# A change to a kernel

A Trainium2 kernel in raw Bass for eight cores. Each change is traced through the code before it is run; then its result is given, and at the end why.

## The inputs

From the reference program:

~~~python
kernel_name = 'mk_lm_tower_d2_tok_ids256_r4_a35104'
~~~

The reference program's inputs, by name, type and shape, before any split over the cores:

~~~text
x: int32 [16, 512]
itok_BS_0_255: int32 [16, 512]
itok_BS_0_511: int32 [16, 512]
itok_BS_0_127: int32 [16, 512]
itok_BS_0_63: int32 [16, 512]
itok_BS_0_3: int32 [16, 512]
L0_tok_E_et: float32 [64, 16]
L0_tok_E_fc: float32 [64, 16]
L0_tok_E_sc: float32 [128, 16]
L0_tok_E_of: float32 [128, 16]
L0_tok_E_tt: float32 [64, 16]
L0_tok_E_rc: float32 [4, 16]
L0_tok_W: float32 [64, 96]
L0_tok_b: float32 [64]
L0_tok_gamma: float32 [64]
L0_tok_beta: float32 [64]
L0_attn_fwd_log_real: float32 [64]
L0_attn_fwd_imag: float32 [64]
L0_attn_fwd_log_Delta: float32 [64]
L0_attn_fwd_B_real: float32 [64, 64]
L0_attn_fwd_B_imag: float32 [64, 64]
L0_attn_fwd_C_real: float32 [64, 64]
L0_attn_fwd_C_imag: float32 [64, 64]
L0_attn_fwd_D: float32 [64]
L0_attn_bwd_log_real: float32 [64]
L0_attn_bwd_imag: float32 [64]
L0_attn_bwd_log_Delta: float32 [64]
L0_attn_bwd_B_real: float32 [64, 64]
L0_attn_bwd_B_imag: float32 [64, 64]
L0_attn_bwd_C_real: float32 [64, 64]
L0_attn_bwd_C_imag: float32 [64, 64]
L0_attn_bwd_D: float32 [64]
L0_ffn_Wq_pk: float32 [64, 512]
L0_ffn_pk_keys: float32 [2, 64, 8, 32]
L0_ffn_Wq: float32 [64, 512]
L0_ffn_keys_table: float32 [32768, 64]
L0_ffn_values_table: float32 [32768, 64]
L0_ffn_Wo: float32 [512, 64]
L1_attn_qkv_w: float32 [64, 192]
L1_attn_qkv_b: float32 [192]
L1_attn_proj_w: float32 [64, 64]
L1_attn_proj_b: float32 [64]
L1_ffn_router_w: float32 [8, 64]
L1_ffn_w1: float32 [8, 64, 64]
L1_ffn_b1: float32 [8, 64]
L1_ffn_w2: float32 [8, 64, 64]
L1_ffn_b2: float32 [8, 64]
~~~

## The kernel

This version passes the check below. Parts that the changes do not touch are left out, as marked.

~~~python
from contextlib import ExitStack
import numpy as np
import concourse.bass as bass
from concourse import mybir
F32 = mybir.dt.float32
F32R = mybir.dt.float32r
F16 = mybir.dt.float16
BF16 = mybir.dt.bfloat16
I32 = mybir.dt.int32
ALU = mybir.AluOpType
ACT = mybir.ActivationFunctionType
AX = mybir.AxisListType
P = 128
CORES = 8
BATCH, S, D = 16, 512, 64
B = BATCH // CORES
TT = S // P
NT = B * TT
# ... lines 19 to 24 left out
H = 8
DK = 32
NK = 64
JT = NK * NK // P
TOPK = 16
SHIFT = 44.0
CAP = 2 * SHIFT
# ... lines 32 to 35 left out
W = 64
# ... lines 37 to 40 left out
class Chain:
    def __init__(self, eng, sem, base=0):
        self.eng, self.sem, self.base, self.n = eng, sem, base, 0
    def add(self, ins):
        ins.then_inc(self.sem, 1)
        self.n += 1
        return self.base + self.n
    def after(self, count):
        self.eng.wait_ge(self.sem, count)
    def wait(self):
        self.after(self.base + self.n)
    def link(self, ins):
        self.add(ins)
        self.wait()
def warm_up(nc, k, n, out=7):
    for _ in range(n):
        nc.tensor.matmul(k["bank"][out][:, 0:P], k["ident"][:], k["ident"][:], start=True, stop=True)
def half_table(mem, i):
    tiles, at = slice(i * JT // 2, (i + 1) * JT // 2), slice(splits(i * JT // 2), splits((i + 1) * JT // 2))
# ... lines 60 to 62 left out
def measure(nc, k, ch, g, to):
    norm, V = k["norm"], nc.vector
# ... lines 65 to 71 left out
    at = slice(g * TT, (g + 1) * TT)
    V.tensor_scalar(norm["var"][:, at], norm["mean_var"][:, at, 1], EPS, None, ALU.add).then_inc(norm["measured"], 1)
    ch.link(V.tensor_tensor(to[:, at, :], k["h"][:, at, :], bcast(norm["mean_var"][:, at, 0:1], [P, TT, D]), ALU.subtract))
def deviate(nc, k, act, turn, g):
    norm, at = k["norm"], slice(g * TT, (g + 1) * TT)
    act.wait_ge(norm["measured"], B * turn + g + 1)
    nc.scalar.activation(norm["std"][:, at], norm["var"][:, at], ACT.Sqrt).then_inc(norm["rooted"], 1)
def normalise(nc, k, e, ch, turn, g, to):
    norm, V, at = k["norm"], nc.vector, slice(g * TT, (g + 1) * TT)
    e.wait_ge(norm["rooted"], B * turn + g + 1)
    ch.link(V.reciprocal(norm["scale"][:, at], norm["std"][:, at]))
    return V.tensor_tensor(to[:, at, :], to[:, at, :], bcast(norm["scale"][:, at].unsqueeze(2), [P, TT, D]), ALU.mult)
def bcast(ap, shape):
    return ap.broadcast_to(shape)
def program(nc, io, out):
    with ExitStack() as ctx:
        def sb(name, shape, dt=F32, scope=ctx):
            return scope.enter_context(nc.sbuf_tensor(name, shape, dt))
        bank = [ctx.enter_context(nc.psum_tensor(f"bank{i}", [P, 512], F32)) for i in range(8)]
# ... lines 91 to 119 left out
        with ExitStack() as mem:
            k["mem"] = {
                "xt": sb("k_xt", [P, B * S], F32R, scope=mem),
                "keyhigh": sb("k_keyhigh", [P, H, 2 * NK], F32R, scope=mem),
                "keylow": sb("k_keylow", [D, H, 2 * NK], F32R, scope=mem),
# ... lines 125 to 134 left out
                "loaded": [mem.enter_context(nc.semaphore(f"k_table{i}")) for i in range(2)],
            }
            with ExitStack() as ssm:
                k["ssm"] = {
# ... lines 139 to 144 left out
                    "keyw": sb("keyw", [D, H, 2 * NK], scope=ssm),
# ... lines 146 to 154 left out
def front(nc, io, k):
    bank, ssm, mem, h, ident = k["bank"], k["ssm"], k["mem"], k["h"], k["ident"]
    COL, ROWTAB, INW, EMBED, KEYS = bank[0], bank[1], bank[2], bank[3:3 + B], bank[6:8]
    ANGLES = FINE + S // FINE
    POOL_HOT, ACT_HOT = (0, 1), (2, 3)
    with ExitStack() as c:
        def sb(name, shape, dt=F32):
            return c.enter_context(nc.sbuf_tensor(name, shape, dt))
# ... lines 163 to 193 left out
        keys = sb("keys", [DK, 2 * H, NK])
# ... lines 195 to 198 left out
        ones_ready, sums_ready, mean_ready, tern_ready, rowtab_ready, pieced, hot_pool, hot_act, off_ready, z_ready, z_copied = (
            sem(x) for x in ("ones", "sums", "mean", "tern", "rowtab", "pieced", "hotpool", "hotact", "off", "z", "copied"))
        rates, decays, radius, angles, sines, unit, inverse, coeff, g_ready, inw_ready, inw_copied = (
            sem(x) for x in ("rates", "decays", "radius", "angles", "sines", "unit", "inverse", "coeff", "g", "inw", "inwcopied"))
        merged, copied, masks, dve, pch, thigh = (
            sem(x) for x in ("merged", "keycopied", "masks", "dve", "pch", "thigh"))
# ... lines 205 to 209 left out
        def fine(f):
            return bcast(trig[:, f, :, 0:FINE].unsqueeze(2), SHAPE)
        def coarse(f):
            return bcast(trig[:, f, :, FINE:].unsqueeze(3), SHAPE)
# ... lines 214 to 218 left out
        def _(sp):
# ... lines 220 to 223 left out
            for chn, parts in VOCAB.items():
                for which, first, n in parts:
                    sp.dma_start(ids[first:first + n, chn], bcast(io[f"id{which}"].unsqueeze(0), [n, B, S])).then_inc(ids_in, 16)
            for dst, src in ((wt[EMB:EMB + 1, :], io["w_bias"]), (tab[:], io["tables_t"])):
                sp.dma_start(dst, src).then_inc(tables_in, 16)
            for dst, src in ((ident[:], io["ident"]), (bx[:], io["ssm_b"]), (cx[:], io["ssm_c"]), (dx[:], io["ssm_d"]),
                             (sgn[:], io["sign_half"]), (ssm["gamma_beta"][:], io["gamma_beta"])):
                sp.dma_start(dst, src).then_inc(ssm_in, 16)
            for dst, src in ((wpk[:], io["wq_pk_t"]), (keys[:], io["pk_keys_t"])):
                sp.dma_start(dst, src).then_inc(keys_in, 16)
            for dst, src in ((mem["sel"][:], io["pair_sel"]), (mem["ident16"][:], io["ident16"]), (ssm["wq"][:], io["wq"]),
                             (mem["wo"][:], io["wo"]), (selz32[:], io["tile_sel"]), (causal[:], io["causal"])):
                sp.dma_start(dst, src).then_inc(consts_in, 16)
            tail = k["tail"]
            for dst, src in ((ssm["w2in"], "w2"), (tail["vmask"], "half_rows"), (tail["wqk"], "w_qk"),
                             (tail["wv"], "w_v"), (tail["wp"], "w_p"), (tail["hmask"], "head_rows"),
                             (tail["router"], "router_t"), (tail["w1"], "w1")):
                sp.dma_start(dst[:], io[src]).then_inc(tail["loaded"], 16)
# ... lines 242 to 245 left out
        def _(act):
            A = nc.scalar
            act.wait_ge(rates_in, 16)
            A.activation(v(LR), prm[:, :, 0], ACT.Exp).then_inc(rates, 1)
            A.activation(v(DEL), prm[:, :, 2], ACT.Exp).then_inc(rates, 1)
            act.wait_ge(decays, 2)
            A.activation(v(R), v(AD), ACT.Exp).then_inc(radius, 1)
            A.activation(ssm["decay"][:], v(AD), ACT.Exp).then_inc(radius, 1)
            act.wait_ge(ids_in, 7 * 16)
            for i, chn in enumerate(ACT_HOT):
                n = ROWS[chn]
                A.activation(off[0:n, i], ids[0:n, chn].rearrange("p b t -> p (b t)"), ACT.Abs, bias=rowid[0:n, chn:chn + 1],
                             scale=-1.0).then_inc(off_ready, 1)
                act.wait_ge(off_ready, i + 1)
                A.activation(hot[0:n, chn].rearrange("p b t -> p (b t)"), off[0:n, i], ACT.Relu, bias=1.0, scale=-1.0).then_inc(hot_act, 1)
            act.wait_ge(angles, 1)
            A.activation(trig[:].rearrange("p f d n -> p (f d n)"), ang[:].rearrange("p f d n -> p (f d n)"), ACT.Sin).then_inc(sines, 1)
            for b in range(B):
                act.wait_ge(z_ready, b + 1)
                A.activation(h[:, b * TT:(b + 1) * TT, :], EMBED[b][:, 0:TT * D].rearrange("p (t d) -> p t d", t=TT),
# ... lines 266 to 273 stand in the diff
            raw, high, _ = first_table(0)
            A.activation(high, raw, ACT.Copy).then_inc(thigh, 1)
            act.wait_ge(inw_ready, 1)
            A.activation(ssm["inw"][:], INW[0:D, :].rearrange("p (d j s) -> p d j s", d=2, j=2), ACT.Copy).then_inc(inw_copied, 1)
            for b in range(B):
                deviate(nc, k, act, AFFINE, b)
        @block.tensor
        def _(pe):
# ... lines 282 to 303 left out
            for i in range(2 * H):
                last = T_.matmul(KEYS[i // H][0:D, (i % H) * NK:(i % H + 1) * NK], wpk[:, i, :], keys[:, i, :],
# ... lines 306 to 314 left out
        def _(pool):
            G = nc.gpsimd
            ch = Chain(pool, pch)
            def tt(o, a, b, op):
                return ch.add(G.tensor_tensor(o, a, b, op))
            def ts(o, a, s1, s2, op0, op1=None):
                return ch.add(G.tensor_scalar(o, a, s1, s2, op0, op1) if op1 is not None else G.tensor_scalar(o, a, s1, s2, op0))
            G.memset(ones[:], 1.0).then_inc(ones_ready, 1)
            pool.wait_ge(ids_in, 7 * 16)
            for chn in POOL_HOT:
                n = ROWS[chn]
                G.tensor_scalar(hot[0:n, chn].rearrange("p b t -> p (b t)"), ids[0:n, chn].rearrange("p b t -> p (b t)"),
                                rowid[0:n, chn:chn + 1], None, ALU.is_equal).then_inc(hot_pool, 1)
            pool.wait_ge(consts_in, 6 * 16)
            G.tensor_copy(mem["cmask"][:], causal[:]).then_inc(masks, 1)
            G.tensor_copy(mem["selz"][:], selz32[:]).then_inc(masks, 1)
            pool.wait_ge(ssm_in, 6 * 16)
            G.tensor_copy(k["identb"][:], ident[:]).then_inc(masks, 1)
            pool.wait_ge(inverse, 1)
# ... lines 334 to 350 left out
            tt(v(CR), v(T0), v(T1), ALU.subtract)
            tt(v(CI), v(T), v(U), ALU.add)
            ch.wait()
            G.tensor_scalar(v(SCI), v(CI), sgn[:, 0:1], None, ALU.mult).then_inc(coeff, 1)
            G.tensor_scalar(v(SCR), v(CR), sgn[:, 0:1], None, ALU.mult).then_inc(coeff, 1)
            outer2 = ids[:, 0:2].bitcast(F32)
            pool.wait_ge(hot_pool, len(POOL_HOT))
            ch.add(G.tensor_tensor(grid(outer2[:, 0]), coarse(0), fine(1), ALU.mult))
            ch.link(G.tensor_tensor(grid(outer2[:, 1]), coarse(1), fine(0), ALU.mult))
            ch.add(G.tensor_tensor(ssm["sin"][:], outer2[:, 0], outer2[:, 1], ALU.add))
            raw, high, low = first_table(0)
            pool.wait_ge(thigh, 1)
            ch.add(G.tensor_tensor(low, raw, high.bitcast(F32), ALU.subtract))
        @block.vector
        def _(e):
            ch = Chain(e, dve)
# ... lines 367 to 369 left out
            def tt(o, a, b, op):
                ch.link(V.tensor_tensor(o, a, b, op))
            def ts(o, a, s1, s2, op0, op1=None):
                ch.link(V.tensor_scalar(o, a, s1, s2, op0, op1) if op1 is not None else V.tensor_scalar(o, a, s1, s2, op0))
            def stt(o, a, s1, b, op0, op1):
                ch.link(V.scalar_tensor_tensor(o, a, s1, b, op0, op1))
# ... lines 376 to 380 left out
            ch.link(V.reciprocal(colsum[:, 3:4], colsum[:, 2:3]))
# ... lines 382 to 386 left out
            tt(tern[:], tern[:], wt[0:EMB, :], ALU.subtract)
# ... lines 388 to 394 left out
            tt(v(U), v(T), v(BD), ALU.subtract)
            tt(v(BHI), v(T), v(U), ALU.subtract)
            tt(v(BLO), v(BD), v(BHI), ALU.subtract)
            e.wait_ge(multiples_in, 16)
            many = bcast(multiple[:].unsqueeze(1), [P, 2, ANGLES])
            ch.add(V.tensor_tensor(kh[:], many, bcast(v(BHI).unsqueeze(2), [P, 2, ANGLES]), ALU.mult))
            tt(kl[:], many, bcast(v(BLO).unsqueeze(2), [P, 2, ANGLES]), ALU.mult)
# ... lines 402 to 415 left out
            ch.link(V.tensor_copy(rowtab[:], ROWTAB[:, 0:4 * D].rearrange("p (c d) -> p c d", c=4)))
            for i, (src, dst) in enumerate(((rowtab[:], left[:, 0]), (left[:, 0], left[:, 1]), (left[:, 1], None))):
                V.tensor_copy(tabp[:, :, i, :], src).then_inc(pieced, 1)
                e.wait_ge(pieced, 2 * i + 1)
                if dst is not None:
                    V.tensor_tensor(dst, src, tabp[:, :, i, :], ALU.subtract).then_inc(pieced, 1)
# ... lines 422 to 426 left out
            V.reciprocal(v(DEN), v(DEN)).then_inc(inverse, 1)
# ... lines 428 to 431 left out
            V.tensor_tensor(trig[:], trig[:], bcast(norm[:].unsqueeze(1), [P, 2, 2, ANGLES]), ALU.mult).then_inc(unit, 1)
# ... lines 433 to 444 left out
            tt(ssm["cos"][:], outer[:, 0], outer[:, 1], ALU.subtract)
# ... lines 446 to 456 left out
            for i, op in enumerate((ALU.mult, ALU.add)):
                ch.wait()
                for b in range(B):
                    at = h[:, b * TT:(b + 1) * TT, :]
                    ch.add(V.tensor_tensor(at, at, bcast(ssm["gamma_beta"][:, i:i + 1, :], [P, TT, D]), op))
# ... lines 462 to 466 left out
def split_biases(nc, rows, b2, left, low, ch):
    G = nc.gpsimd
    ch.link(G.tensor_copy(rows[0:1, :], b2[:]))
    ch.link(G.tensor_tensor(left[:, 0], b2[:], rows[0:1, :], ALU.subtract))
    ch.link(G.tensor_copy(low[:], left[:, 0]))
    ch.link(G.tensor_tensor(left[:, 1], left[:, 0], low[:], ALU.subtract))
    ch.link(G.tensor_copy(rows[32:33, :], low[:]))
    ch.link(G.tensor_copy(rows[64:65, :], left[:, 1]))
def ssm_layer(nc, io, k):
    bank, h, ssm = k["bank"], k["h"], k["ssm"]
    with ExitStack() as c:
        def sb(name, shape, dt=F32):
            return c.enter_context(nc.sbuf_tensor(f"s_{name}", shape, dt))
# ... lines 480 to 486 left out
        both = sb("both", [P, 2, S])
# ... lines 488 to 496 left out
        def _(pe):
# ... lines 498 to 501 left out
            def inputs(g, j):
                pe.wait_ge(xs_ready, g + 1)
                for d in (1, 0):
                    for half in range(2):
                        pe.wait_ge(u_used, g * 4 + 2 * (1 - d) + half + 1)
                        nc.tensor.matmul(bank[1 + 2 * d + half][:], ssm["inw"][:, d, half, :], xs[:, j, :],
# ... lines 508 to 540 left out
        def _(act):
            def copy(g, j):
                act.wait_ge(turned_t, g + 1)
                nc.scalar.activation(xs[:, j, :], bank[0][0:D, :], ACT.Copy).then_inc(xs_ready, 1)
# ... lines 545 to 547 left out
            for half in range(2):
                rows = slice(half * D, (half + 1) * D)
                nc.scalar.activation(mem["keyhigh"][rows], ssm["keyw"][:], ACT.Copy).then_inc(highs, 1)
                nc.scalar.activation(mem["wqhigh"][rows], ssm["wq"][:], ACT.Copy).then_inc(highs, 1)
            raw, high, _ = half_table(mem, 1)
            nc.scalar.activation(high, raw, ACT.Copy).then_inc(highs, 1)
# ... lines 554 to 559 left out
        def _(pool):
            ch = Chain(pool, weights)
            tail = k["tail"]
            pool.wait_ge(tail["loaded"], TAIL_LOADS * 16)
            ch.add(nc.gpsimd.tensor_tensor(tail["w2"][:], bcast(ssm["w2in"][:].unsqueeze(2), [P, EXPERTS // 2, 2, D]),
                                           bcast(tail["vmask"][:].unsqueeze(1).unsqueeze(3), [P, EXPERTS // 2, 2, D]), ALU.mult))
            for g in range(B):
# ... lines 567 to 569 left out
                for half, table in enumerate(("cos", "sin")):
                    nc.gpsimd.tensor_tensor(back[:, g, 1, half, :], state[:, g, 1, :], along(table, 1), ALU.mult).then_inc(backed, 1)
            mem = k["mem"]
            raw, high, low = half_table(mem, 1)
            pool.wait_ge(highs, 5)
            for low, raw, high in ((mem["keylow"][:], ssm["keyw"][:], mem["keyhigh"][0:D]),
                                   (mem["wqlow"][:], ssm["wq"][:], mem["wqhigh"][0:D]), (low, raw, high)):
                ch.add(nc.gpsimd.tensor_tensor(low, raw, high.bitcast(F32), ALU.subtract))
        @block.vector
        def _(e):
            V = nc.vector
            ch = Chain(e, dve)
            e.sem_inc(u_used, 4)
            V.tensor_tensor(pair[:], k["ident"][:, 0:D], k["ident"][:, D:P], ALU.add).then_inc(pair_ready, 1)
            for g in range(B):
                for d in (1, 0):
                    for half, table in enumerate(("cos", "sin")):
                        e.wait_ge(u_ready, 4 * g + 2 * (1 - d) + half + 1)
                        if g and d and half == 0:
                            e.wait_ge(sums, g)
                        V.tensor_tensor(part[:, d, half, :], bank[1 + 2 * d + half][:], along(table, d),
# ... lines 591 to 594 left out
                V.tensor_tensor_scan(state[:, g, 0, :], bcast(ssm["decay"][:, 0:1], [P, S]), turned[:, 0, :], 0.0,
                                     ALU.mult, ALU.add).then_inc(scanned, 1)
                e.wait_ge(sums, g + 1)
                V.tensor_tensor_scan(state[:, g, 1, ::-1], bcast(ssm["decay"][:, 1:2], [P, S]), turned[:, 1, ::-1], 0.0,
                                     ALU.mult, ALU.add).then_inc(scanned, 1)
                e.wait_ge(scanned, 2 * g + 1)
                for half, table in enumerate(("cos", "sin")):
                    V.tensor_tensor(back[:, g, 0, half, :], state[:, g, 0, :], along(table, 0), ALU.mult).then_inc(backed_v, 1)
# ... lines 603 to 610 left out
def candidates():
    runs, at, a = [], 0, 0
    while a < TOPK:
        n = TOPK // (a + 1)
        m = sum(1 for x in range(a, TOPK) if TOPK // (x + 1) == n)
# ... lines 616 to 623 left out
def memory_turns(nc, io, k, t):
    bank, h, ident = k["bank"], k["h"], k["ident"]
    Z = bank[0:4]
    KV, SC, X, Y = bank[4:8]
    SC16, Y16 = SC[:].bitcast(F16), Y[:].bitcast(BF16)
    RUNS, NCAND = candidates()
    CANDS = len(RUNS) + 1
    N = H * B
# ... lines 632 to 639 left out
    with ExitStack() as c:
        def sb(name, shape, dt=F32):
            return c.enter_context(nc.sbuf_tensor(f"k_{name}", shape, dt))
        def sem(name):
            return c.enter_context(nc.semaphore(f"k_{name}"))
        table, thigh, tlow, sel, ident16 = t["table"], t["thigh"], t["tlow"], t["sel"], t["ident16"]
        cmask, selz, identb = t["cmask"], t["selz"], k["identb"]
        halves = sb("halves", [P, TT, 5, 2, NK // 2], F16)
        pieces = sb("pieces", [P, 2, 4, S], F16)
        ew = sb("ew", [P, 4, S])
# ... lines 650 to 656 stand in the diff
        cand = sb("cand", [P, TT, NCAND])
# ... lines 658 to 665 stand in the diff
        zleft = sb("zleft", [P, 2, TT])
        zp = sb("zp", [P, 2, 3, TT], BF16)
        zr = sb("zr", [3 * TT, P], BF16)
        ks = sb("ks", [P, S])
        qs = sb("qs", [P, B, S])
        vp = sb("vp", [P, TT, D])
        pr = sb("pr", [P, 2, S])
        pt = sb("pt", [P, S])
        peak = sb("peak", [P, TT])
# ... lines 675 to 681 stand in the diff
        block = c.enter_context(nc.Block())
        def VP(m):
            return Y if m < N - 1 else X
        def order(m, it):
            return it if m < N - 1 else TT - 1 - it
        def places(m, it):
            if m < N - 1:
                return X, Y, Y, pr[:, it % 2], pt[:]
            return Z[it], (KV, SC)[it % 2], (X, Y)[it % 2], ew[:, it], wt[:, it]
# ... lines 691 to 703 left out
        def table_parts(hd, q):
            at = slice(splits(4 * q), splits(4 * q + 4))
# ... lines 706 to 708 left out
        def _(sp):
# ... lines 710 to 712 left out
                             io["table"][:, hd * JT * P:(hd + 1) * JT * P]).then_inc(t["loaded"][hd % 2], 16)
        @block.gpsimd
        def _(pool):
            G = nc.gpsimd
            def combine(n):
                pool.wait_ge(s["ranked"], 2 * TT * (n + 1))
                G.tensor_tensor(under[:], best[:], bcast(best[:, :, :, 0:1], [P, 2, TT, TOPK]), ALU.subtract).then_inc(s["cands"], 1)
                pool.wait_ge(s["cands"], CANDS * n + 1)
                for a, m, cnt, at in RUNS:
# ... lines 722 to 736 stand in the diff
        def _(pe):
            T = nc.tensor
            def scores(n, i):
                x, low, b = i // 2, i % 2, n % B
                if n and i == 0:
                    pe.wait_ge(s["pieces"], 2 * n)
                to, at = SC[:, x * P:(x + 1) * P], slice(b * S + x * P, b * S + (x + 1) * P)
                if low:
                    last = T.matmul(to, t["xt"][0:D, at], t["keylow"][:, n // B, :], start=False, stop=True)
                else:
                    T.matmul(to, t["xt"][:, at], t["keyhigh"][:, n // B, :], start=True, stop=False)
                if i == 2 * TT - 1:
# ... lines 749 to 755 stand in the diff
                    for x in range(TT):
                        at = bb * S + x * P
                        last = T.transpose(SC16[:, at:at + P], halves[:, x, 2 * r + bb:2 * r + bb + 2].rearrange("p b q k -> p (b q k)"), ident16[:])
                last.then_inc(s["abturned"], 1)
            def pair_scores(g):
                n, jp = tile_at(g)
                if jp % (JT // 2) == 0:
                    pe.wait_ge(s["pieces"], 2 * n + 2 * jp // JT + 1)
# ... lines 764 to 767 left out
            def product(g, part):
# ... lines 769 to 785 left out
                elif part == 1 and split(jp):
                    T.matmul(KV[:], tlow[:, hd % 2, at, :], whigh[:, r, :], start=False, stop=False)
                elif part == 2 and split(jp):
                    pe.wait_ge(s["wlow"], split_before(g) + 1)
                    T.matmul(KV[:], thigh[:, hd % 2, at, :], wlow[:, r, :], start=False, stop=end).then_inc(s["product"], 1)
            def query(n):
# ... lines 792 to 794 left out
                at = slice(b * S, (b + 1) * S)
# ... lines 796 to 798 left out
            def zinv_row(m):
                pe.wait_ge(s["zpieces"], m + 1)
                if m:
                    pe.wait_ge(s["added"], 4 * m)
                T.transpose(Y16[0:3 * TT, 0:P], zp[:, m % 2].rearrange("p a t -> p (a t)"), identb[:]).then_inc(s["zrow"], 1)
# ... lines 804 to 819 left out
            def sim(m, it):
# ... lines 821 to 823 left out
                rows = slice(hd % 2 * D, (hd % 2 + 1) * D)
# ... lines 825 to 827 left out
                to = places(m, it)[0]
                if 0 < 4 * m + i and m < N - 1:
                    pe.wait_ge(s["prob"], 4 * m + i)
                if it:
                    T.matmul(to[:, 0:w - P], qs[rows, b, it * P:w], ks[rows, 0:w - P], start=True, stop=True)
                T.matmul(to[:, w - P:w], qs[rows, b, it * P:w], ks[rows, w - P:w], start=True, stop=False)
                T.matmul(to[:, w - P:w], identb[:], cmask[:], start=False, stop=True).then_inc(s["sim"], 1)
            def prob_turn(m, it):
                i = order(m, it)
                _, to, _, prob, _ = places(m, it)
# ... lines 838 to 840 left out
                elif it == 0:
# ... lines 842 to 845 left out
                for x in range(it + 1):
                    last = T.transpose(to[:, x * P:(x + 1) * P], prob[:, x * P:(x + 1) * P], ident[:])
                last.then_inc(s["probt"], 1)
            def att_out(m, it, x):
                i = order(m, it)
                _, _, to, _, turned = places(m, it)
# ... lines 852 to 857 left out
                last = T.matmul(to[:, 0:D], turned[:, x * P:(x + 1) * P], vp[:, x, :], start=(x == 0), stop=(x == it))
                if x == it:
                    last.then_inc(s["attout"], 1)
            for b in range(B):
                for x in range(TT):
                    last = T.transpose(Z[b][0:D, x * P:(x + 1) * P], k["normal"][:, b * TT + x, :], ident[:])
                last.then_inc(s["xturned"], 1)
            pe.wait_ge(s["xlow"], 1)
            for i in range(2 * TT):
                scores(0, i)
            warm_up(nc, k, 37)
            pe.wait_ge(s["xlow"], B)
# ... lines 870 to 873 left out
            for i in range(2 * TT):
                scores(1, i)
            for n in range(N):
                m, ahead = n - 1, n + 1 < N
                for jp in range(JT):
# ... lines 879 to 894 left out
                    for i in range(4):
                        if SCORES_AT <= jp < SCORES_AT + 2 and n + 2 < N:
                            scores(n + 2, 4 * (jp - SCORES_AT) + i)
# ... lines 898 to 920 left out
                if it < TT - 1:
                    for x in range(it + 2):
                        att_out(N - 1, it + 1, x)
            att_out(N - 1, 0, 0)
            warm_up(nc, k, 8, out=4)
        @block.scalar
        def _(act):
            A = nc.scalar
# ... lines 929 to 936 stand in the diff
            def high(n):
# ... lines 938 to 945 stand in the diff
            def exps(g):
                act.wait_ge(s["zready"], g + 1)
                if g >= 4:
                    act.wait_ge(s["weight"], g - 3)
                A.activation(ew[:, g % 4, :], Z[g % 4][:], ACT.Exp).then_inc(s["exp"], 1)
            def high_weights(g):
                act.wait_ge(s["weight"], g + 1)
                A.activation(whigh[:, g % RING, :], wt[:, g % RING, :], ACT.Copy).then_inc(s["whigh"], 1)
            def copy_query(n):
                act.wait_ge(s["qready"], n // B // 2 * B + n % B + 1)
                A.activation(qs[:, n % B, :], X[:], ACT.Copy, scale=D ** -0.5).then_inc(s["qcopy"], 1)
            def copy_kv(m):
# ... lines 958 to 960 left out
                A.activation(kvs[:], KV[:], ACT.Copy).then_inc(s["kvcopy"], 1)
            def zr_copy(m):
                act.wait_ge(s["zrow"], m + 1)
                A.activation(zr[:], Y16[0:3 * TT, 0:P], ACT.Copy).then_inc(s["zrcopy"], 1)
            def att_exp(m, it):
# ... lines 966 to 968 left out
                sims, _, _, prob, _ = places(m, it)
                if 4 * m + i > 1 and m < N - 1:
                    act.wait_ge(s["probt"], 4 * m + max(i - 1, 0))
                A.activation(prob[:, 0:w], sims[:, 0:w], ACT.Exp, bias=peak[:, it:it + 1],
                             accum_out=rsum[:, it:it + 1]).then_inc(s["prob"], 1)
            def att_copy(m, it):
# ... lines 975 to 977 left out
                _, probt, _, _, turned = places(m, it)
                if 4 * m + i and m < N - 1:
                    act.wait_ge(s["attout"], 4 * m + i)
                A.activation(turned[:, 0:w], probt[:, 0:w], ACT.Copy).then_inc(s["ptcopy"], 1)
            for b in range(B):
                act.wait_ge(s["xturned"], b + 1)
                A.activation(t["xt"][0:D, b * S:(b + 1) * S], Z[b][0:D, :], ACT.Copy).then_inc(s["xhigh"], 1)
# ... lines 985 to 1031 left out
        def _(e):
            V = nc.vector
            ch = Chain(e, s["dve"])
            def table_high(hd, q):
                raw, high, _ = table_parts(hd, q)
# ... lines 1037 to 1040 left out
                V.tensor_copy(high, raw).then_inc(s["thigh"], 1)
            def table_low(hd, q):
                raw, high, low = table_parts(hd, q)
                e.wait_ge(s["thigh"], (hd - 1) * QUADS + q + 1)
                V.tensor_tensor(low, raw, high.bitcast(F32), ALU.subtract).then_inc(s["tlow"], 1)
            done = {}
            def rank_top(n, x):
                if x == 0:
                    e.wait_ge(s["sscopy"], n + 1)
# ... lines 1050 to 1060 stand in the diff
                    V.max(best[:, a, x, 8:16], rest[:, x, a, :]).then_inc(s["ranked"], 1)
            def select_top(n, x):
                if x == 0:
                    e.wait_ge(s["cands"], CANDS * (n + 1))
                    if n:
                        e.wait_ge(s["tops"], n)
                done["ftop", x] = ch.add(V.max(final[:, x, 0:8], cand[:, x, :]))
            def select_drop(n, x):
                ch.after(done["ftop", x])
# ... lines 1070 to 1132 stand in the diff
                    e.wait_ge(s["product"], g - RING + 1)
                V.scalar_tensor_tensor(wt[:, g % RING, :], Z[g % 4][:], -SHIFT, ew[:, g % 4, :], ALU.is_ge,
                                       ALU.mult).then_inc(s["weight"], 1)
            def high_weights(g):
                e.wait_ge(s["weight"], g + 1)
                V.tensor_copy(whigh[:, g % RING, :], wt[:, g % RING, :]).then_inc(s["vhigh"], 1)
            def scale_keys(m):
                e.wait_ge(s["kvcopy"], m + 1)
                e.wait_ge(s["zbcast"], m + 1)
                rows = slice(m // B % 2 * D, (m // B % 2 + 1) * D)
                V.tensor_tensor(ks[rows, :], Y[0:D, :], kvs[D:P, :], ALU.mult).then_inc(s["kready"], 1)
            def scale_values(m):
                e.wait_ge(s["vproj"], m + 1)
                V.tensor_tensor(vp[:], VP(m)[:, 0:TT * D].rearrange("p (t d) -> p t d", t=TT),
                                bcast(zi[:, m % 2, :].unsqueeze(2), [P, TT, D]), ALU.mult).then_inc(s["vready"], 1)
# ... lines 1148 to 1151 left out
                V.tensor_reduce(peak[:, it:it + 1], places(m, it)[0][:, 0:w], AX.X, ALU.max, negate=True).then_inc(s["peaked"], 1)
            def att_add(m, it):
                i = order(m, it)
                e.wait_ge(s["prob"], 4 * m + i + 1)
                ch.add(V.reciprocal(rinv[:, it:it + 1], rsum[:, it:it + 1]))
                e.wait_ge(s["attout"], 4 * m + i + 1)
                ch.wait()
                at = h[:, m % B * TT + it, :]
                V.scalar_tensor_tensor(at, places(m, it)[2][:, 0:D], rinv[:, it:it + 1], at, ALU.mult, ALU.add).then_inc(s["added"], 1)
# ... lines 1161 to 1172 stand in the diff
                V.tensor_tensor(t["xt"][D:P, at], Z[b][0:D, :], t["xt"][0:D, at].bitcast(F32), ALU.subtract).then_inc(s["xlow"], 1)
            for at in sorted(STEPS):
                for step, i in STEPS[at]:
                    step(0, i)
            weights(0)
            for n in range(N):
                m, ahead = n - 1, n + 1 < N
                for jp in range(JT):
                    if m >= 0:
# ... lines 1182 to 1190 left out
                    if ahead:
                        for step, i in STEPS.get(jp, ()):
# ... lines 1193 to 1214 left out
def window_attention(nc, io, k):
    bank, h, ident = k["bank"], k["h"], k["ident"]
# ... lines 1217 to 1219 left out
    with ExitStack() as c:
        def sb(name, shape, dt=F32):
            return c.enter_context(nc.sbuf_tensor(f"w_{name}", shape, dt))
# ... lines 1223 to 1236 left out
        low = sb("low", [P, 2, H, W])
# ... lines 1238 to 1241 left out
        ones, turned, xs_ready, qk_ready, q_ready, k_ready, kblk_ready, v_ready, vblk_ready, scored, \
            lowered, exped, pturned, pt_ready, o_ready, o_scaled, oturned, ot_ready, projected, added, dve = (
                sem(x) for x in ("ones", "turned", "xs", "qk", "q", "k", "kblk", "v", "vblk", "scored",
                                 "lowered", "exped", "pturned", "pt", "o", "oscaled", "oturned", "ot", "proj", "added",
# ... lines 1246 to 1250 left out
        def _(sp):
            sp.dma_start(b2[:], io["b2"]).then_inc(b2_in, 16)
        @block.tensor
        def _(pe):
# ... lines 1255 to 1274 left out
            def scores(g, j, x):
# ... lines 1276 to 1278 left out
                pe.wait_ge(lowered, 4 * g + x + 1)
                last = T.matmul((S0, S1)[x % 2][:], q[:, j, x, :], kblk[:, j, x].rearrange("p h t -> p (h t)"), start=True, stop=True)
                last.then_inc(scored, 1)
            def turn_probs(g, x):
                pe.wait_ge(exped, 4 * g + x + 3)
                pe.wait_ge(pt_ready, 4 * g + x + 1)
                for pair in range(H // 2):
                    s = slice(pair * P, (pair + 1) * P)
# ... lines 1287 to 1327 left out
            scores(0, 0, 0)
            scores(0, 0, 1)
            queries_keys(1)
            scores(0, 0, 2)
            turn_probs(0, 0)
            for i in range(B * TT):
# ... lines 1334 to 1336 left out
                if i + 3 < B * TT:
                    scores((i + 3) // TT, (i + 3) // TT, (i + 3) % TT)
# ... lines 1339 to 1352 left out
        def _(act):
            A = nc.scalar
            def copy_in(g):
                act.wait_ge(turned, g + 1)
                A.activation(xs2[0:D, g], bcast(XT[0:D, :].rearrange("p (w t) -> p w t", w=NW).unsqueeze(2), [D, NW, 2, W]),
                             ACT.Copy).then_inc(xs_ready, 1)
            def copy_qk(g, j):
# ... lines 1360 to 1364 left out
                for a in range(2):
                    A.activation(kk[a * D:(a + 1) * D], v[D:P, :, a, :], ACT.Copy).then_inc(k_ready, 1)
                for a in range(2):
                    A.activation(q[a * D:(a + 1) * D, j, :, a * W:(a + 1) * W], v[0:D, :, a, :], ACT.Copy,
                                 scale=HD ** -0.5).then_inc(q_ready, 1)
            def exp(g, x):
                act.wait_ge(lowered, 4 * g + x + 3)
                A.activation(ex[:, x % 2, :], low[:, x % 2].rearrange("p h t -> p (h t)"), ACT.Exp).then_inc(exped, 1)
            def copy_probs(g, x):
                act.wait_ge(pturned, 4 * g + x + 1)
                A.activation(pt[:, x % 2, :], (PT0, PT1)[x % 2][:], ACT.Copy).then_inc(pt_ready, 1)
            def copy_out(g):
# ... lines 1377 to 1379 left out
                A.activation(raw[:], OUT[g % 2][:], ACT.Copy).then_inc(raw_ready, 1)
            def copy_turned(g):
# ... lines 1382 to 1384 left out
                A.activation(ot[0:D, :], TAIL[0:D, :], ACT.Copy).then_inc(ot_ready, 1)
# ... lines 1386 to 1407 left out
        def _(pool):
            G = nc.gpsimd
            def key_blocks(g, j):
                pool.wait_ge(k_ready, 2 * g + 2)
                for x in range(TT):
                    G.tensor_tensor(kblk[:, j, x], bcast(kk[:, x].unsqueeze(1), [P, H, W]),
                                    bcast(hmask[:].unsqueeze(2), [P, H, W]), ALU.mult).then_inc(kblk_ready, 1)
            for g in range(B):
                G.memset(xs2[D:D + 1, g], 1.0).then_inc(ones, 1)
                pool.wait_ge(ones, g + 1)
            G.memset(q[:], 0.0).then_inc(zeroed, 1)
            pool.wait_ge(zeroed, 1)
            G.memset(ot[D:D + 1, :], 1.0).then_inc(ones, 1)
# ... lines 1421 to 1424 left out
            G.memset(k["tail"]["one"][:], 1.0).then_inc(ones, 1)
            pool.wait_ge(ones, B + 2)
            G.memset(k["tail"]["b2rows"][:], 0.0).then_inc(ones, 1)
# ... lines 1428 to 1430 left out
        def _(e):
            V = nc.vector
            ch = Chain(e, dve)
            def lower(g, x):
# ... lines 1435 to 1438 left out
                V.tensor_tensor(low[:, x % 2], s, bcast(mx[:, x % 2, :].unsqueeze(2), [P, H, W]), ALU.subtract).then_inc(lowered, 1)
            def value_blocks(g, j):
                e.wait_ge(v_ready, g + 1)
                V.tensor_tensor(vblk[:, j, :, :, 0:HD], VAL[g][:].rearrange("p (n a d) -> p n a d", a=2, d=HD),
                                bcast(vmask[:].unsqueeze(1).unsqueeze(3), [P, NW * H // 2, 2, HD]), ALU.mult).then_inc(vblk_ready, 1)
            def scale(g):
# ... lines 1445 to 1449 left out
                V.tensor_tensor(o[:].rearrange("p x (h d) -> p x h d", h=H), out[:, :, :, 0:HD],
                                bcast(rs[:].unsqueeze(3), [P, TT, H, HD]), ALU.mult).then_inc(o_scaled, 1)
            def add(g):
                at = slice(g * TT, (g + 1) * TT)
                e.wait_ge(projected, g + 1)
                V.tensor_tensor(h[:, at, :], h[:, at, :], TAIL[:, 0:TT * D].rearrange("p (x d) -> p x d", x=TT),
                                ALU.add).then_inc(added, 1)
            e.sem_inc(lowered, 2)
# ... lines 1458 to 1481 left out
def experts(nc, k, out):
    bank, h, ident = k["bank"], k["h"], k["ident"]
    XT, LG, HID, OUT = bank[0:2], bank[2], bank[3:5], bank[5:7]
    E, PAIRS = EXPERTS, EXPERTS // 2
    with ExitStack() as c:
        def sb(name, shape, dt=F32):
            return c.enter_context(nc.sbuf_tensor(f"e_{name}", shape, dt))
# ... lines 1489 to 1494 left out
        low = sb("low", [P, NT, E])
# ... lines 1496 to 1498 left out
        top = sb("top", [P, NT, 8])
        rest = sb("rest", [P, NT, E])
# ... lines 1501 to 1504 left out
        stored, ones, turned, xs_ready, routed, lowered, exped, hid_ready, gelued, out_ready, out_used, \
            summed, added, dve, skipped = (
                sem(x) for x in ("stored", "ones", "turned", "xs", "routed", "lowered", "exped", "hid",
# ... lines 1508 to 1512 left out
        def _(sp):
            to = out.rearrange("(t p) d -> p t d", p=P)
            for g in range(B):
                sp.wait_ge(added, g + 1)
                sp.dma_start(to[:, rows(g), :], h[:, rows(g), :]).then_inc(stored, 16)
            sp.wait_ge(stored, 16 * B)
        @block.tensor
        def _(pe):
# ... lines 1521 to 1563 left out
        def _(act):
            A = nc.scalar
            for g in range(B):
                act.wait_ge(turned, g + 1)
                A.activation(xs[0:D, g, :], XT[g][0:D, :], ACT.Copy).then_inc(xs_ready, 1)
            act.wait_ge(lowered, 1)
            A.activation(ex[:], low[:], ACT.Exp).then_inc(exped, 1)
            for i in range(B * PAIRS):
                act.wait_ge(hid_ready, i + 1)
                A.activation(hid[:, i // PAIRS, i % PAIRS, :], HID[i % 2][:], ACT.Gelu).then_inc(gelued, 1)
        @block.gpsimd
        def _(pool):
            G = nc.gpsimd
            G.memset(xs[D:D + 1], 1.0).then_inc(ones, 1)
            pool.wait_ge(ones, 1)
            G.tensor_tensor(h[:], h[:], k["normal"][:], ALU.add).then_inc(skipped, 1)
        @block.vector
        def _(e):
            V = nc.vector
            ch = Chain(e, dve)
            def choose():
                scores = LG[:, 0:NT * E].rearrange("p (x e) -> p x e", x=NT)
                e.wait_ge(routed, B)
                ch.link(V.tensor_reduce(mx[:], scores, AX.X, ALU.max))
                V.tensor_tensor(low[:], scores, bcast(mx[:].unsqueeze(2), [P, NT, E]), ALU.subtract).then_inc(lowered, 1)
# ... lines 1589 to 1604 left out
            def weigh(x):
# ... lines 1606 to 1608 left out
                V.tensor_tensor(weighed[:, x % 2], OUT[x % 2][:].rearrange("p (e d) -> p e d", e=E),
                                bcast(comb[:, x, :].unsqueeze(2), [P, E, D]), ALU.mult).then_inc(out_used, 1)
# ... lines 1611 to 1643 left out
    ssm = [{n: f[f"L0_attn_{d}_{n}"] for n in ("log_real", "imag", "log_Delta", "B_real", "B_imag", "C_real", "C_imag", "D")}
           for d in ("fwd", "bwd")]
# ... lines 1646 to 1697 left out
~~~

## The check

Each version is built for the chip and then run in the instruction-level simulator with its race detector on. The run must end, and the outputs must be finite and agree with the reference within bounds. A version can fail by a data race, a semaphore race, a deadlock, NaN or inf, wrong values, a read of memory that it has not written, or a refusal by the build. The simulator fills memory that was never written with NaN and refuses most reads of bytes that still belong to an earlier tile.

## Change 1, to the kernel above

~~~diff
--- before.py
+++ after.py
@@ -266,8 +266,8 @@
                              ACT.Copy).then_inc(z_copied, 1)
             act.wait_ge(merged, 1)
             for half in range(2):
-                A.activation(ssm["keyw"][:, :, half * NK:(half + 1) * NK],
-                             KEYS[half][0:D, :].rearrange("p (h n) -> p h n", h=H), ACT.Copy).then_inc(copied, 1)
+                A.activation(ssm["keyw"][:].rearrange("p h (b a n) -> p h b a n", b=2, a=2)[:, :, :, half, :],
+                             KEYS[half][0:D, :].rearrange("p (h b n) -> p h b n", h=H, b=2), ACT.Copy).then_inc(copied, 1)
             for b in range(B):
                 deviate(nc, k, act, EMBEDDING, b)
             act.wait_ge(mem["loaded"][0], 16)
@@ -650,7 +650,7 @@
         wt = sb("w", [P, RING, S])
         whigh = sb("whigh", [P, RING, S], F32R)
         wlow = sb("wlow", [P, RING, S], F32R)
-        ss = sb("ss", [P, TT, 2, NK])
+        ss = sb("ss", [P, TT, 2, 2, NK // 2])
         rest = sb("rest", [P, TT, 2, NK])
         best = sb("best", [P, 2, TT, TOPK])
         under = sb("under", [P, 2, TT, TOPK])
@@ -658,8 +658,8 @@
         crest = sb("crest", [P, TT, NCAND])
         final = sb("final", [P, TT, TOPK])
         junk = sb("junk", [P, 2, TT, TOPK])
-        sm = sb("sm", [P, 2, TT])
-        ab = sb("ab", [P, TT, 5, NK // 2])
+        sm = sb("sm", [P, TT])
+        shift = sb("shift", [P, TT, 2, 2])
         zsum = sb("zsum", [P, TT])
         zi = sb("zi", [P, 2, TT])
         kvs = sb("kvs", [P, S])
@@ -675,7 +675,7 @@
         rsum = sb("rsum", [P, TT])
         rinv = sb("rinv", [P, TT])
         s = {x: sem(x) for x in (
-            "xturned", "xhigh", "xlow", "zpieces", "scores", "sscopy", "ranked", "cands", "offsets",
+            "xturned", "xhigh", "xlow", "zpieces", "zinv", "finals", "pool", "scores", "sscopy", "ranked", "cands", "offsets",
             "tops", "zexp", "abready", "abturned", "hi", "lo", "pieces", "zready", "exp", "weight", "whigh", "vhigh", "wlow", "thigh",
             "tlow", "product", "kvcopy", "qready", "qcopy", "zrow", "zrcopy", "zbcast", "kready", "vproj", "vready",
             "sim", "peaked", "prob", "probt", "ptcopy", "attout", "added", "dve")}
@@ -722,15 +722,42 @@
                     o = cand[:, :, at:at + m * cnt].rearrange("p t (m c) -> p t m c", m=m)
                     G.tensor_tensor(o, bcast(under[:, 0, :, a:a + m].unsqueeze(3), [P, TT, m, cnt]),
                                     bcast(under[:, 1, :, 0:cnt].unsqueeze(2), [P, TT, m, cnt]), ALU.add).then_inc(s["cands"], 1)
+            pch = Chain(pool, s["pool"])
+            def offsets(n):
+                pool.wait_ge(s["finals"], TT * (n + 1))
+                pch.link(G.tensor_scalar(sm[:], final[:, :, TOPK - 1], -(1.0 + 2.0 ** -20), 2.0 ** -16, ALU.mult, ALU.add))
+                if n:
+                    pool.wait_ge(s["abready"], n)
+                    pool.wait_ge(s["zexp"], n)
+                G.tensor_scalar(shift[:, :, :, 1], bcast(sm[:].unsqueeze(2), [P, TT, 2]), CAP, -SHIFT, ALU.min, ALU.add).then_inc(s["offsets"], 1)
+                pool.wait_ge(s["offsets"], n + 1)
+                G.tensor_tensor(junk[:, 0], final[:], bcast(shift[:, :, 0, 1:2], [P, TT, TOPK]), ALU.add).then_inc(s["tops"], 1)
+            def inverse_pieces(n):
+                j = n % 2
+                pool.wait_ge(s["zinv"], n + 1)
+                if n >= 2:
+                    pool.wait_ge(s["zrow"], n - 1)
+                pch.link(G.tensor_copy(zp[:, j, 0], zi[:, j, :]))
+                pch.link(G.tensor_tensor(zleft[:, 0], zi[:, j, :], zp[:, j, 0], ALU.subtract))
+                pch.link(G.tensor_copy(zp[:, j, 1], zleft[:, 0]))
+                pch.link(G.tensor_tensor(zleft[:, 1], zleft[:, 0], zp[:, j, 1], ALU.subtract))
+                G.tensor_copy(zp[:, j, 2], zleft[:, 1]).then_inc(s["zpieces"], 1)
             def low_weights(g):
                 high_ready(pool, g)
                 r = g % RING
                 G.tensor_tensor(wlow[:, r, :], wt[:, r, :], whigh[:, r, :].bitcast(F32), ALU.subtract).then_inc(s["wlow"], 1)
             combine(0)
+            offsets(0)
+            inverse_pieces(0)
             for n in range(N):
                 for jp in range(JT):
-                    if jp == 9 and n + 1 < N:
-                        combine(n + 1)
+                    if n + 1 < N:
+                        if jp == 9:
+                            combine(n + 1)
+                        if jp == 19:
+                            offsets(n + 1)
+                        if jp == 27:
+                            inverse_pieces(n + 1)
                     if split(jp):
                         low_weights(n * JT + jp)
         @block.tensor
@@ -749,7 +776,7 @@
                     last.then_inc(s["scores"], 1)
             def turn_pieces(n, r):
                 if r == 0:
-                    pe.wait_ge(s["lo"], n + 1)
+                    pe.wait_ge(s["lo"], 2 * n + 2)
                 else:
                     pe.wait_ge(s["pieces"], 2 * n + 1)
                 for bb in range(2):
@@ -929,8 +956,8 @@
             def copy_scores(n):
                 act.wait_ge(s["scores"], n + 1)
                 if n:
-                    act.wait_ge(s["abready"], n)
-                A.activation(ss[:].rearrange("p t a k -> p (t a k)"), SC[:], ACT.Copy).then_inc(s["sscopy"], 1)
+                    act.wait_ge(s["ranked"], 2 * TT * n)
+                A.activation(ss[:].rearrange("p t b a k -> p (t b a k)"), SC[:], ACT.Copy).then_inc(s["sscopy"], 1)
             def sums(n):
                 act.wait_ge(s["tops"], n + 1)
                 A.activation(junk[:, 1], junk[:, 0], ACT.Exp).then_inc(s["zexp"], 1)
@@ -938,8 +965,9 @@
                 act.wait_ge(s["abready"], n + 1)
                 if n:
                     act.wait_ge(s["abturned"], 2 * n)
-                A.activation(halves[:].rearrange("p t b q k -> p (t b) q k")[:, :, 0, :],
-                             ab[:].rearrange("p t b k -> p (t b) k"), ACT.Copy).then_inc(s["hi"], 1)
+                src = SC[:].rearrange("p (t b k) -> p t b k", t=TT, b=4)
+                A.activation(halves[:, :, 0:4, 0, :], src, ACT.Copy).then_inc(s["hi"], 1)
+                A.activation(halves[:, :, 4, 0, :], src[:, :, 0, :], ACT.Copy).then_inc(s["hi"], 1)
             def copy_pieces(n, r):
                 act.wait_ge(s["abturned"], 2 * n + r + 1)
                 A.activation(pieces[:, n % 2, 2 * r:2 * r + 2, :].rearrange("p b t -> p (b t)"), SC16, ACT.Copy).then_inc(s["pieces"], 1)
@@ -1050,11 +1078,11 @@
                     if n:
                         e.wait_ge(s["cands"], CANDS * n)
                 for a in range(2):
-                    done["top", x] = ch.add(V.max(best[:, a, x, 0:8], ss[:, x, a, :]))
+                    done["top", x] = ch.add(V.max(best[:, a, x, 0:8], ss[:, x, :, a, :]))
             def rank_drop(n, x):
                 ch.after(done["top", x])
                 for a in range(2):
-                    done["drop", x] = ch.add(V.match_replace(rest[:, x, a, :], best[:, a, x, 0:8], ss[:, x, a, :], -3e38))
+                    done["drop", x] = ch.add(V.match_replace(rest[:, x, a, :].rearrange("p (b k) -> p b k", b=2), best[:, a, x, 0:8], ss[:, x, :, a, :], -3e38))
             def rank_next(n, x):
                 ch.after(done["drop", x])
                 for a in range(2):
@@ -1070,63 +1098,30 @@
                 done["fdrop", x] = ch.add(V.match_replace(crest[:, x, :], final[:, x, 0:8], cand[:, x, :], -3e38))
             def select_next(n, x):
                 ch.after(done["fdrop", x])
-                done["final"] = ch.add(V.max(final[:, x, 8:16], crest[:, x, :]))
-            def offset(n, _):
-                ch.after(done["final"])
-                done["sm"] = ch.add(V.tensor_scalar(sm[:, 0, :], final[:, :, TOPK - 1], -(1.0 + 2.0 ** -20), 2.0 ** -16,
-                                                    ALU.mult, ALU.add))
-            def offset_cap(n, _):
-                ch.after(done["sm"])
-                V.tensor_scalar(sm[:, 1, :], sm[:, 0, :], CAP, -SHIFT, ALU.min, ALU.add).then_inc(s["offsets"], 1)
-            def shift_tops(n, _):
-                e.wait_ge(s["offsets"], n + 1)
-                V.tensor_tensor(junk[:, 0], final[:], bcast(sm[:, 1, :].unsqueeze(2), [P, TT, TOPK]),
-                                ALU.add).then_inc(s["tops"], 1)
+                V.max(final[:, x, 8:16], crest[:, x, :]).then_inc(s["finals"], 1)
             def sum_tops(n, _):
                 e.wait_ge(s["zexp"], n + 1)
                 done["zsum"] = ch.add(V.tensor_reduce(zsum[:], junk[:, 1], AX.X, ALU.add))
-            def lowered(n, i):
-                k2 = NK // 2
-                if i == 0:
+            def lowered(n, a):
+                if a == 0:
                     e.wait_ge(s["ranked"], 2 * TT * (n + 1))
-                    if n:
-                        e.wait_ge(s["hi"], n)
-                a, out, src = ((0, ab[:, :, 0:3:2, :], ss[:, :, 0, :]), (0, ab[:, :, 4:5, :], ss[:, :, 0, 0:k2]),
-                               (1, ab[:, :, 1:4:2, :], ss[:, :, 1, :]))[i]
-                m = out.shape[2]
-                done["ab"] = ch.add(V.tensor_tensor(out, src.rearrange("p t (b k) -> p t b k", b=m),
-                                                    bcast(best[:, a, :, 0:1].unsqueeze(3), [P, TT, m, k2]), ALU.subtract))
-            def shifted(n, _):
+                to = SC[:].rearrange("p (t b a k) -> p t b a k", t=TT, b=2, a=2)[:, :, :, a, :]
+                done["ab"] = ch.add(V.tensor_tensor(to, to, bcast(best[:, a, :, 0:1].unsqueeze(3), [P, TT, 2, NK // 2]), ALU.subtract))
+            def bounded(n, _):
                 ch.after(done["ab"])
                 e.wait_ge(s["offsets"], n + 1)
-                done["ab"] = ch.add(V.tensor_tensor(ab[:, :, 1:4:2, :], ab[:, :, 1:4:2, :],
-                                                    bcast(sm[:, 1, :].unsqueeze(2).unsqueeze(3), [P, TT, 2, NK // 2]), ALU.add))
-            def bounded(n, _):
-                ch.after(done["ab"])
-                V.tensor_scalar(ab[:], ab[:], -30000.0, None, ALU.max).then_inc(s["abready"], 1)
-            def zinv(n, i):
-                j = n % 2
-                if i == 0:
-                    ch.after(done["zsum"])
-                else:
-                    ch.after(done["z"])
-                if i == 0:
-                    done["z"] = ch.add(V.reciprocal(zi[:, j, :], zsum[:]))
-                elif i == 1:
-                    done["z"] = ch.add(V.tensor_copy(zp[:, j, 0], zi[:, j, :]))
-                elif i == 2:
-                    done["z"] = ch.add(V.tensor_tensor(zleft[:, 0], zi[:, j, :], zp[:, j, 0], ALU.subtract))
-                elif i == 3:
-                    done["z"] = ch.add(V.tensor_copy(zp[:, j, 1], zleft[:, 0]))
-                elif i == 4:
-                    done["z"] = ch.add(V.tensor_tensor(zleft[:, 1], zleft[:, 0], zp[:, j, 1], ALU.subtract))
-                else:
-                    V.tensor_copy(zp[:, j, 2], zleft[:, 1]).then_inc(s["zpieces"], 1)
-            def low(n, _):
-                e.wait_ge(s["hi"], n + 1)
-                v = halves[:].rearrange("p t b q k -> p (t b) q k")
-                V.tensor_tensor(v[:, :, 1, :], ab[:].rearrange("p t b k -> p (t b) k"), v[:, :, 0, :],
-                                ALU.subtract).then_inc(s["lo"], 1)
+                to = SC[:].rearrange("p (n k) -> p n k", k=NK // 2)
+                V.scalar_tensor_tensor(to, to, -30000.0,
+                                       bcast(shift[:].rearrange("p t b a -> p (t b a)").unsqueeze(2), [P, 4 * TT, NK // 2]),
+                                       ALU.max, ALU.add).then_inc(s["abready"], 1)
+            def low(n, i):
+                e.wait_ge(s["hi"], 2 * n + i + 1)
+                at, src = ((slice(0, 4), slice(0, 4)), (slice(4, 5), slice(0, 1)))[i]
+                V.tensor_tensor(halves[:, :, at, 1, :], SC[:].rearrange("p (t b k) -> p t b k", t=TT, b=4)[:, :, src, :],
+                                halves[:, :, at, 0, :], ALU.subtract).then_inc(s["lo"], 1)
+            def inverse(n, _):
+                ch.after(done["zsum"])
+                V.reciprocal(zi[:, n % 2, :], zsum[:]).then_inc(s["zinv"], 1)
             def weights(g):
                 e.wait_ge(s["exp"], g + 1)
                 if g >= RING:
@@ -1161,12 +1156,12 @@
             STEPS = {0: [(rank_top, 0), (rank_top, 1)], 1: [(rank_top, 2)], 2: [(rank_top, 3), (rank_drop, 0)],
                      3: [(rank_drop, 1)], 4: [(rank_drop, 2), (rank_next, 0)], 5: [(rank_drop, 3)],
                      6: [(rank_next, 1), (rank_next, 2)], 7: [(rank_next, 3)],
-                     8: [(lowered, 0)], 9: [(lowered, 1)], 10: [(lowered, 2)],
+                     9: [(lowered, 0)], 10: [(lowered, 1)],
                      12: [(select_top, 0), (select_top, 1)], 13: [(select_top, 2), (select_top, 3)],
                      14: [(select_drop, 0), (select_drop, 1)], 15: [(select_drop, 2), (select_drop, 3)],
                      16: [(select_next, 0), (select_next, 1)], 17: [(select_next, 2), (select_next, 3)],
-                     18: [(offset, 0)], 19: [(offset_cap, 0)], 20: [(shift_tops, 0), (shifted, 0)], 21: [(bounded, 0)], 23: [(low, 0)], 24: [(sum_tops, 0)]}
-            STEPS |= {25 + i: [(zinv, i)] for i in range(6)}
+                     21: [(bounded, 0)], 23: [(low, 0), (low, 1)], 24: [(sum_tops, 0)], 25: [(inverse, 0)]}
+            ch.link(V.memset(shift[:], 0.0))
             for b in range(B):
                 at = slice(b * S, (b + 1) * S)
                 e.wait_ge(s["xhigh"], b + 1)
~~~

### Trace

1. Hunks in order.
- Front: `ssm["keyw"]` columns go from (half, n) to (b, a, n).
- `ss` becomes `[P, TT, 2, 2, 32]`. `ab` goes, `sm` shrinks, and `shift [P, TT, 2, 2]` is new.
- Semaphores `zinv`, `finals` and `pool` are added.
- Pool gains `offsets` and `inverse_pieces`, called at jp 19 and 27.
- PE: `turn_pieces` waits `lo` 2n+2.
- ACT: `copy_scores` waits `ranked` 8n, and `high` becomes two copies out of bank SC, each incrementing `hi`.
- Vector: max and match_replace read a strided `ss`. `lowered`, `bounded` and `low` work on SC itself. `inverse` replaces zinv step 0. STEPS are re-timed and a memset of `shift` is added.

2. Is the key permutation consistent? `KEYS[half]` holds h·64+n, split as (h b n) with b=2 and n=32. The destination `[:, :, :, half, :]` is `[D, 8, 2, 32]`, the same shape as the source. Score column x·128 + b·64 + a·32 + k therefore holds key 32b+k of half a. `ss[:, x, :, a, :]` reads b then k, which is the original key order, and `rest` is stored as (b k) over 64. Both sides of match_replace are `[P, 2, 32]`, so the values agree.

3. Do the pieces keep their order? The old `ab` slots were A0, B0, A1, B1, A0. The new SC slot b·2+a gives A0, B0, A1, B1, and `halves[:, :, 4]` comes from `src[:, :, 0, :]`, which is A0. The transposed pairs (0,1), (1,2), (2,3) and (3,4) are unchanged.

4. Operands of the new Vector work. `lowered` takes SC (PSUM) and `best` (SBUF), and `bounded` takes SC and `shift` (SBUF), so each has one PSUM tensor input. The PSUM writes are fp32, which the Trainium skill's PSUM page allows. `shift` flattened as t·4+b·2+a matches the 16 runs of 32 columns. The clamp now comes before the add, so the floor moves at most to about -30044, which fits fp16 and stays far below -SHIFT. The tops use `shift[:, :, 0, 1:2]`, the same offset.

5. Who writes `shift` entries with a=0? `ch.link(V.memset(shift[:], 0.0))` precedes every step on Vector. Pool's first write of a=1 waits `finals` ≥ 4, which Vector raises only after that linked memset. There is no unwritten read and no race.

6. Re-use of `shift`, `junk`, `sm` and `final` for n=1. Pool waits `finals` 8, writes `sm`, then waits `abready` 1 (`bounded(0)` finished) and `zexp` 1 (ACT finished `junk[:, 0]`, which itself followed `tops` 1). `select_top(1)` waits `tops` 1 before overwriting `final`. `junk[:, 1]` is rewritten by ACT after `tops` 2. That follows `finals` 8, issued after Vector waited on `done["zsum"]` in `inverse(0)`. This closes.

7. `zsum`, `zi` and `zp`. `sum_tops(1)` needs `zexp` 2, hence Pool's `offsets(1)`, which follows `inverse_pieces(0)` and its wait on `zinv` 1, so `zsum` has been read. For n=2, `zp[:, 0]` waits `zrow` ≥ 1, which is `zinv_row(0)`. The pieces are linked by `pch`. `zleft[:, 1]` is read by an unlinked last copy, but the next write is one turn later, after `pch` waits on later Pool instructions, which cover that copy. The `zi` write keeps its old slot, 25. `scale_values` is placed in lines left out.

8. Does `copy_scores` overwrite `ss` early? It waits `ranked` 8n, and each `ranked` increment comes after the drop that last read `ss`. `best` is rewritten by `rank_top(n+1)` after `sscopy` n+2. That follows scores(n+1), which waited `pieces` 2(n+1), hence `lo` and `abready` of n. All ordered.

9. Can PE touch SC while Vector works in it? scores(n, 0) waits `pieces` 2n, and `turn_pieces(n, 0)` waits `lo` 2n+2, after both `low` reads. Attention uses SC only for m = N-1. `lowered` waits `ranked`, later than `sscopy`, so ACT's score copy is out of the bank.

10. Deadlock? Pool at jp 19 waits for Vector's step at jp 17, which depends on earlier weights and products. Vector's `bounded` at jp 21 waits for Pool at jp 19. Vector's `inverse` at 25 precedes Pool's 27. In the prologue, `offsets(0)` needs `finals` 4 and `bounded(0)` needs `offsets` 1, with no cycle. ACT's and PE's exact slots are in lines left out, and no printed wait closes a cycle.

11. Now ACT and Vector inside bank SC. ACT issues, with no wait between:
`A.activation(halves[:, :, 0:4, 0, :], src, ...).then_inc(s["hi"], 1)` and
`A.activation(halves[:, :, 4, 0, :], src[:, :, 0, :], ...).then_inc(s["hi"], 1)`.
Vector runs `low(n, 0)` after `e.wait_ge(s["hi"], 2 * n + i + 1)`. For n=0, i=0 that is `hi` ≥ 1, met when the first copy ends. The second copy starts right behind the first and reads SC on all 128 partitions. `low(0, 0)` reads SC over all 512 columns. Does anything order these two? Vector's wait for `hi` 2 stands only before `low(0, 1)`, and ACT waits for nothing from Vector after `abready`. Nothing orders them.

12. Is a read against a read harmless? By bytes it is: `low(n, 0)` reads `halves` slots 0 to 3 with q=0, while the second copy writes slot 4. By bank it is not. The Trainium skill's PSUM page states that ScalarE and VectorE reading one bank and quadrant at once raise `PSUM_COLLISION`, reads against reads included. The old code had `ab` and `halves` in SBUF here, so this exposure is new. It repeats for every n: at n=1 `low(1, 0)` waits `hi` 3 and the second copy raises it to 4, and at N-1 the pair is 2N-1 and 2N.

13. Other same-bank pairs: `bounded` against `high` is ordered by `abready`, and `low(n, 1)` comes after both copies. Only the pair in step 11 stays open.

14. Weighing. Values, shapes, first writes and waits elsewhere close. The one open place is the read of SC by `low(n, 0)` beside ACT's second `high` copy, unordered from the first head on. If the detector treats two engines reading one bank as a conflict, it fires there first. If it only compares bytes with a writer among them, the version passes. The forecast leans to the bank conflict.

Verdict before the run: it fails with a data race (chance of passing: 44 in 100).

### Result

The version failed with a data race.

~~~text
PsumBankConflict: PSUM bank conflict (core 0): DVE READ(bank5) and the earlier Activation READ(bank5) both use PSUM bank 5, partitions 0-31, and nothing orders them: the earlier instruction is Activation instruction #36 and engine DVE is only synchronized with Activation instructions through #35.
Prior Instruction I-7478 : ACT Activation out=[dt.float16@k_halves_set+256:[[1280, 128], [320, 4], [1, 32]]] in=[dt.float32@bank5_set:[[512, 128], [128, 4], [1, 32]], 0, 1, 0] func=ActivationFunctionType.Copy  update:S[k_hi]++1
Current Instruction I-10551 : DVE TensorTensor wait:S[k_hi]>=1 out=[dt.float16@k_halves_set+32:[[1280, 128], [320, 4], [64, 4], [1, 32]]] in=[dt.float32@bank5_set:[[512, 128], [1, 512]], dt.float16@k_halves_set:[[1280, 128], [320, 4], [64, 4], [1, 32]]] op=AluOpType.subtract  update:S[k_lo]++1
~~~

## Trying a fix

Steps 11 and 12 found it. Activation #36 is the second `high` copy, `k_halves_set+256`. DVE's `low(0, 0)`, waiting `k_hi`>=1, is synchronized only through #35, so both read bank5 unordered. `low` needs both counts, `2 * n + 2`, before either part.

~~~diff
--- before.py
+++ after.py
@@ -1116,5 +1116,5 @@
                                        ALU.max, ALU.add).then_inc(s["abready"], 1)
             def low(n, i):
-                e.wait_ge(s["hi"], 2 * n + i + 1)
+                e.wait_ge(s["hi"], 2 * n + 2)
                 at, src = ((slice(0, 4), slice(0, 4)), (slice(4, 5), slice(0, 1)))[i]
                 V.tensor_tensor(halves[:, :, at, 1, :], SC[:].rearrange("p (t b k) -> p t b k", t=TT, b=4)[:, :, src, :],
~~~

The wait now covers both ACT copies of the turn, so neither `low` reads SC beside one. The two copies are adjacent on ACT with no wait between them, so no cycle appears, and `hi` totals stay at two per turn. No memory is added. The next `hi` increment follows a later `abready`, after this wait. What remains is a second fault hidden behind the first, in a slot that rests on left-out lines. Chance of passing: 88 in 100.

The patched version passed the check.

The pass confirms that waiting for both `high` copies closes the bank conflict, and no second fault showed; the patched version was not run on a chip. It is a cure: Vector now starts `low(n, 0)` after the second of ACT's two `high` reads of SC. It gives up only the overlap of those two reads, which was the fault. `low(n, 1)` already waited for `2 * n + 2`, and the printed lines show no other place to mend.

## Why change 1 failed

The rule that decides the case comes from the message and from the Trainium skill's PSUM page: two engines may not use one bank and quadrant together, reads against reads included. Before the change `high` and `low` read `ab` in SBUF, where that rule does not reach.

On a chip, overlapping reads would do harm: the page measures `PSUM_COLLISION` and mostly wrong data for colliding readers. This kernel on a chip: not run.

The trace in hindsight. Step 11 decided it, and step 12 was right to refuse to close the pair on disjoint bytes. Recounted, these hold: `hi` 3 and 4 at n=1, `finals` 4 and 8, `ranked` 8 per turn and the floor of about -30044. The result settles step 14's doubt: the detector does object to two reads of one bank. Steps 7 and 10 rested partly on left-out lines (where `scale_values` stands, and ACT's and PE's slots); the patched version leaves those lines alone, and its run ended without a race or a deadlock.

To carry over. When a change moves an intermediate from SBUF into a PSUM bank and splits its reader into several instructions on one engine, check that every access by another engine to the same bank and quadrant is ordered, before or after, against each of them, even if both only read. A wait for a count that the first of them reaches does not cover the others.
